# A change to a kernel

A Trainium2 kernel in raw Bass. Each change is traced through the code before it is run; then its result is given, and at the end why.

## The inputs

From the reference program:

~~~python
kernel_name = 'mk_seq_preln_d1_jaxref_r8_f1b352'
~~~

The reference program's inputs, by name, type and shape:

~~~text
L0_attn_x: float32 [8, 512, 128]
L0_attn_g: float32 [1]
L0_attn_uv_w: float32 [640, 128]
L0_attn_gamma: float32 [2, 128]
L0_attn_beta: float32 [2, 128]
L0_attn_w_rel: float32 [255]
L0_attn_o_w: float32 [128, 256]
L0_attn_res_scale: float32 [128]
L0_ffn_gamma: float32 [128]
L0_ffn_beta: float32 [128]
L0_ffn_Wr: float32 [128, 8]
L0_ffn_br: float32 [8]
L0_ffn_W1: float32 [8, 128, 512]
L0_ffn_b1: float32 [8, 512]
L0_ffn_W2: float32 [8, 512, 128]
L0_ffn_b2: float32 [8, 128]
~~~

## The kernel

This version passes the check below. Parts that the changes do not touch are left out, as marked.

~~~python
import concourse.bass as bass
from concourse import mybir
from contextlib import ExitStack
BATCH, L, D, S, E = 8, 512, 128, 128, 256
NE, F, TOPK = 8, 512, 2
P = 128
T = L // P
NT = BATCH * T
ROWS = BATCH * L
REGION = ROWS + P
SLOTS = NE * REGION + P
NSLOT = 16
FIRST, OLD = 5, 6
NA = FIRST * L * TOPK // P - (NE - 1)
NB0 = (FIRST * L * TOPK - NA * P + NE * (P - 1)) // P
NB1 = (OLD * L * TOPK - NA * P + NE * (P - 1)) // P
NB2 = ((OLD + 1) * L * TOPK - NA * P + NE * (P - 1)) // P
LV = 4
NBLK = ROWS * TOPK // P + NE - 1
NB = NBLK - NA
RW = D + 2
NOWHERE = ROWS * TOPK + 808
EPS = 1e-5
POOL_A, POOL0, ROPE, SOFT, TOP, POS = 9, 19, 4, 10, 6, 5
SEG_AT = 13
WARM, FILL = 10, 3
TABA, TAIL_AT, TABB = 16, 2, 23
HALF = S // 2
PARTS = ((0, 0), (0, 1), (1, 0))
MID_AT, XN_AT, ROUTER_AT, EXP_AT, PREFIX_AT, COUNT_AT = 2, 3, 5, 7, 8, 10
SCATTER_AT, TAILS_AT, ADD_AT, RES_AT = 11, 29, 52, 4
NLAST, OWN_AT = 4, 8
ADD_LATE_AT = 71
COPY_AT = 3
NPUT = NBLK - NLAST
WROW = F + D + T
def build_layer(nc, x, g, uv_w, gamma, beta, w_rel, o_w, res_scale, ffn_gamma, ffn_beta,
                Wr, br, W1, b1, W2, b2, rope_cos, rope_sin, out):
    f32, f32r, u32, i32 = mybir.dt.float32, mybir.dt.float32r, mybir.dt.uint32, mybir.dt.int32
    ALU = mybir.AluOpType
    ACT = mybir.ActivationFunctionType
    AX = mybir.AxisListType.X
    slots = nc.dram_tensor("slots", [SLOTS, RW], f32).ap()
    y2 = nc.dram_tensor("y2", [ROWS * TOPK, D], f32).ap()
    w_long = nc.dram_tensor("w_long", [1, 3 * P], f32).ap()
    c_long = nc.dram_tensor("c_long", [NE, D], f32).ap()
    NREL = w_rel.shape[1]
    ctx = ExitStack()
    with ctx:
        def sb(name, shape, dt=f32):
            return ctx.enter_context(nc.sbuf_tensor(name, shape, dt))
        def sem(name):
            return ctx.enter_context(nc.semaphore(name))
        def ps(name, shape):
            return ctx.enter_context(nc.psum_tensor(name, shape, f32))
        B_xT, B_m = ps("B_xT", [P, 512]), ps("B_m", [P, 512])
        B_uv, B_S, B_o = ps("B_uv", [P, 1024]), ps("B_S", [P, 2, 512]), ps("B_o", [P, 1024])
        B_T = (B_xT[:, 0:P], B_S[:, 0, 0:P])
        B_h = (B_uv[:, 0:F], B_uv[:, F:2 * F])
        B_y = (B_o[:, 0:D], B_o[:, 512:512 + D])
        ident = sb("ident", [P, P])
        flip = sb("flip", [P, P])
        ones = sb("ones", [P, P])
        before = sb("before", [P, P])
# ... lines 65 to 77 left out
        G = sb("G", [P, 2, 2 * P], f32r)
        w_last = sb("w_last", [P, 1])
        ident_r = sb("ident_r", [P, P], f32r)
        g_col = sb("g_col", [P, 1])
        gb_both = sb("gb_both", [P, 2, 2, 2])
        gb, gb_far = gb_both[:, 0], gb_both[:, 1]
        rope_tab = sb("rope_tab", [P, 2, L])
        cosT, sinT = rope_tab[:, 0, :], rope_tab[:, 1, :]
        rope_beta = sb("rope_beta", [P, 2, L])
        res_rep = sb("res_rep", [P, D])
        fg_col = sb("fg_col", [P, 1])
        fb_col = sb("fb_col", [P, 1])
        br_rep = sb("br_rep", [P, NE])
        wr_sb = sb("wr_sb", [P, NE])
        W1s = sb("W1s", [P, NE, WROW])
        W2s = sb("W2s", [P, NE * F])
        b1_rows = sb("b1_rows", [NE * T + 8, P])
        b1_min = sb("b1_min", [P, NE * T])
        b1_max = sb("b1_max", [P, NE * T])
        b2_rows = sb("b2_rows", [NE, D])
        c_rows = sb("c_rows", [NE, D])
        d_b1 = W1s[:, :, F:]
        x_all = sb("x_all", [P, NT, D])
        acc = sb("acc", [P, NT, D])
        b1_cols = acc[:, NT // 2:NT // 2 + 2, :].rearrange("p t d -> p (t d)").rearrange("p (i m) -> p i m", m=NE)
        st1 = sb("st1", [P, T, 6])
        mv1 = sb("mv1", [P, T, 2])
        c1 = sb("c1", [P, T])
        pw1 = sb("pw1", [P, 2, T])
        rs1 = sb("rs1", [P, 2, 2, T])
        rg = sb("rg", [P, T])
        mrg = sb("mrg", [P, T])
# ... lines 110 to 125 left out
        K = sb("K", [P, T, L])
# ... lines 127 to 179 left out
        xbT = sb("xbT", [P, 2, P])
        hT = K[:, 0:2, :]
        owner_i = sb("owner_i", [P, NLAST], i32)
        owner = sb("owner", [P, NLAST])
        token = sinT
        one_hot = (K[:, 2, :], K[:, 3, :], go[:, 0, :], go[:, 1, :])
        B_late = (B_xT[:, 0:D], B_S[:, 0, 0:D], B_S[:, 1, 0:D], B_m[:, 0:D])
        W1c = [b[:, :, :].rearrange("p k l -> p (k l)")[:, 0:WROW] for b in (t1, t2, qk, s_rel)]
        yd = sb("yd", [P, 2, D])
        yb = u2[:, :, :].rearrange("p q l -> p (q l)").rearrange("p (n d) -> p n d", n=NSLOT)
        fin = [x_all[:, b * T * TOPK:(b + 1) * T * TOPK, :].rearrange("p (t k) d -> p t k d", k=TOPK) for b in range(4)]
        fin += [w.rearrange("p k l -> p (k l)").rearrange("p (t k d) -> p t k d", t=T, k=TOPK)
                for w in (base2[:, :, :], th_v[:, :].rearrange("p (k l) -> p k l", k=2))]
        fin += [v2[:, q, :, :].rearrange("p t (k d) -> p t k d", k=TOPK) for q in range(2)]
        s_dve0, s_act0 = sem("setup_dve_step"), sem("table_loaded")
        s_ld_ow = sem("ow_loaded")
        s_ld_uvw, s_ld_b1, xs_rest, s_ld_skew = sem("uvw_loaded"), sem("b1_loaded"), sem("first_rows_scaled"), sem("skew_loaded")
        s_ld_sin, s_ld_cos = sem("sin_loaded"), sem("cos_loaded")
        s_w_row, s_ld_rep, s_ld_w1 = sem("bias_row_filled"), sem("rep_loaded"), sem("w1_loaded")
        s_ld_w2_first, s_ld_w2_next, s_ld_w2 = sem("w2_first_loaded"), sem("w2_next_loaded"), sem("w2_loaded")
        s_ld_b2 = sem("b2_loaded")
        s_ld_g, s_ld_affine, s_ld_last = sem("g_loaded"), sem("ffn_affine_loaded"), sem("last_bias_loaded")
        s_pool0 = sem("pool_constants")
        s_wT_ps, s_wT = sem("weights_transposed_psum"), sem("weights_transposed")
        s_b1_ps, s_b1 = sem("b1T_ps"), sem("b1T_step")
        s_c_ps, s_c_rows, s_c_out, s_d = sem("c_rows_ps"), sem("c_rows_ready"), sem("c_rows_stored"), sem("d_loaded")
        first_var, first_rstd = sem("first_mean_var"), sem("first_mean_rstd")
        x_loaded = sem("x_loaded")
        ln1_step, ln1_var, ln1_rstd = sem("ln1_step"), sem("ln1_var"), sem("ln1_rstd")
        mr1_ready, rg_ready, xs_ready, z_ready, res_step = sem("mr1_ready"), sem("rg_ready"), sem("xs_ready"), sem("z_ready"), sem("res_step")
        xT_ps, xT_ready, xT_split = sem("xT_ps"), sem("xT_ready"), sem("xT_split")
        proj_ps, silu_done = sem("proj_ps"), sem("silu_done")
        base_ready, beta_step, rope_step = sem("first_base_ready"), sem("rope_beta_step"), sem("rope_step")
        s_ps, k_step = sem("scores_ps"), sem("k_step")
        av_ps, gated, ow_ps, x1_ready = sem("av_ps"), sem("gated"), sem("ow_ps"), sem("x1_ready")
# ... lines 215 to 238 left out
        def after(eng, s, value):
            if not isinstance(value, int) or value > 0:
                eng.wait_ge(s, value)
        def tok(b):
            return bass.ds(b * T, T)
        def apart(eng):
            eng.sem_inc(takes_wait[eng.engine], 1)
        def pipeline(eng):
            def at(t):
                return [b if 0 <= b < BATCH else None for b in (t + 2, t + 1, t, t - 1)] + [t]
            for t in range(1, BATCH):
                yield at(t)
        def loads_of(n):
            return 16 * (n // NSLOT + 1)
        def puts_below(k, end):
            return 16 * len(range(k, end, NSLOT))
        def y2_rows(b):
            return y2[b * L * TOPK:(b + 1) * L * TOPK, :].rearrange("(t p k) d -> p t (k d)", p=P, k=TOPK)
        def out_rows(b):
            return out[b, :, :].rearrange("(t p) d -> p t d", p=P)
        def zero_tails(eng, experts):
            for e in experts:
                row = eng.value_load(tail_pos[0:1, e:e + 1], min_val=0, max_val=SLOTS - 2 * P)
                eng.dma_start(slots[bass.ds(row, P), :], zrow[:, :]).then_inc(tails, 16)
        @block.sync
        def _(sp):
            def load_x(b):
                if b > 0:
                    sp.wait_ge(x_loaded, 16 * b)
                sp.dma_start(x_all[:, b * T:(b + 1) * T, :],
                             x[b, :, :].rearrange("(t p) d -> p t d", p=P)).then_inc(x_loaded, 16)
            load_x(0)
            sp.dma_start(uvw_raw[:, :, :], uv_w.rearrange("(c p) d -> p c d", p=P)).then_inc(s_ld_uvw, 16)
            with nc.allow_non_contiguous_dma(reason="128 words each, once"):
                sp.dma_start(b1_rows[0:NE * T, :], b1.rearrange("e (c p) -> (e c) p", p=P)).then_inc(s_ld_b1, 16)
                for k, w in enumerate((gamma, beta)):
                    near, far = NE * T + 2 * k, NE * T + 4 + 2 * k
                    sp.dma_start(b1_rows[near:near + 2, :], w).then_inc(s_ld_b1, 16)
                    for lo, hi in ((0, HALF), (HALF, 0)):
                        sp.dma_start(b1_rows[far:far + 2, lo:lo + HALF], w[:, hi:hi + HALF]).then_inc(s_ld_b1, 16)
                sp.dma_start(g_col[:, :], g.partition_broadcast(P)).then_inc(s_ld_g, 16)
                def load_W2(lo, hi, loaded):
                    sp.dma_start(W2s[:, lo * F:hi * F].rearrange("p (e c d) -> p e c d", e=hi - lo, c=T),
                                 W2[lo:hi].rearrange("e (c p) d -> p e c d", p=P)).then_inc(loaded, 16)
                sp.dma_start(sinT, rope_sin).then_inc(s_ld_sin, 16)
                load_W2(0, 1, s_ld_w2_first)
                sp.dma_start(cosT, rope_cos).then_inc(s_ld_cos, 16)
                load_x(1)
                load_W2(1, 3, s_ld_w2_next)
                load_x(2)
                load_W2(3, NE, s_ld_w2)
                for rep, vector in ((res_rep, res_scale), (br_rep, br)):
                    sp.dma_start(rep[:, :], vector.partition_broadcast(P)).then_inc(s_ld_rep, 16)
                sp.dma_start(wr_sb[:, :], Wr).then_inc(s_ld_affine, 16)
                sp.dma_start(fg_col[:, :], ffn_gamma.rearrange("(d a) -> d a", a=1)).then_inc(s_ld_affine, 16)
                sp.dma_start(fb_col[:, :], ffn_beta.rearrange("(d a) -> d a", a=1)).then_inc(s_ld_affine, 16)
# ... lines 295 to 305 left out
            sp.wait_ge(s_c_out, 16)
            sp.dma_start(d_b1[:, :, 0:D], c_long.partition_broadcast(P)).then_inc(s_d, 16)
            def copy_rows(b):
                sp.wait_ge(xs2_ready, b + 1)
                after(sp, scattered[b % 2], 16 * TOPK * T * (b // 2))
                sp.dma_start(rows[:, b % 2, 1, :, 0:D], rows[:, b % 2, 0, :, 0:D]).then_inc(xn_copied[b % 2], 16)
            for b in range(BATCH - 2):
                copy_rows(b)
            def load_block(n):
                k = n % NSLOT
                row = sp.value_load(row_tab[0:1, n:n + 1], min_val=0, max_val=SLOTS - P)
                sp.dma_start(xb[:, k, :], slots[bass.ds(row, P), :]).then_inc(blk_loaded[k], 16)
            def load_results(b):
                sp.dma_start(fin[b].rearrange("p t k d -> p t (k d)"), y2_rows(b)).then_inc(fin_loaded[b], 16)
# ... lines 320 to 354 left out
            def last_load(eng, t):
                eng.dma_start(fin[BATCH - 1][:, t].rearrange("p k d -> p (k d)"),
                              y2_rows(BATCH - 1)[:, t, :]).then_inc(late_loaded[t], 16)
            def last_store(eng, t):
                eng.wait_ge(late_step, 2 * T + t + 1)
                eng.dma_start(out_rows(BATCH - 1)[:, t, :], acc[:, (BATCH - 1) * T + t, :]).then_inc(stored, 16)
# ... lines 361 to 370 left out
        def _(pool):
            pool.memset(ones[:, :], 1.0).then_inc(s_pool0, 1)
            pool.memset(ident[:, :], 0.0).then_inc(s_pool0, 1)
            pool.memset(eye8[:, :, :], 0.0).then_inc(s_pool0, 1)
            pool.memset(flip[:, :], 0.0).then_inc(s_pool0, 1)
            pool.memset(minus_half[:, :], -0.5).then_inc(s_pool0, 1)
            pool.wait_ge(s_pool0, 5)
            pool.affine_select(out=ident[:, :], in_=ident[:, :], compare_op=ALU.not_equal, fill=1.0,
                               base=0, pattern=[[-1, P]], channel_multiplier=1).then_inc(s_pool0, 1)
            pool.affine_select(out=before[:, :], in_=ones[:, :], compare_op=ALU.is_gt, fill=0.0,
# ... lines 381 to 400 left out
            def first_pow():
                pool.wait_ge(ln1_var, 1)
                pool.tensor_tensor(rs1[:, 0, 1, :], pw1[:, 1, :], minus_half[:, 0:T], ALU.pow).then_inc(ln1_rstd, 1)
            def first_pow_mean():
                pool.wait_ge(first_var, 1)
                pool.tensor_tensor(rs1[:, 0, 0, :], pw1[:, 0, :], minus_half[:, 0:T], ALU.pow).then_inc(first_rstd, 1)
            def bias_columns():
                ecm = [P, NE, T, NE]
                cols = b1_cols[:, :, :].rearrange("p (e c) m -> p e c m", c=T)
                pool.wait_ge(s_b1, 3)
                pool.tensor_tensor(cols, b1_min[:, :].rearrange("p (e c) -> p e c", c=T).unsqueeze(3).broadcast_to(ecm),
                                   eye8[:, :, :].unsqueeze(2).broadcast_to(ecm), ALU.mult).then_inc(s_b1, 1)
                pool.wait_ge(s_b1, 4)
                pool.tensor_tensor(b1_cols[:, :, :], b1_cols[:, :, :],
                                   b1_max[:, :].unsqueeze(2).broadcast_to([P, NE * T, NE]), ALU.add).then_inc(s_b1, 1)
            def ln1_pow(b, q):
                pool.wait_ge(ln1_var, b + 1)
                after(pool, z_ready, b - 1)
                pool.tensor_tensor(rs1[:, q % 2], pw1[:, :, :],
                                   minus_half[:, :].rearrange("p (a t) -> p a t", a=2),
                                   ALU.pow).then_inc(ln1_rstd, 1)
            def scale_z(b, q):
                pool.wait_ge(z_ready, b + 1)
                pool.tensor_tensor(z[:, q % 2], z[:, q % 2], res_rep[:, :].unsqueeze(1).broadcast_to([P, T, D]),
                                   ALU.mult).then_inc(res_step, 1)
            def add_x(b, q):
                pool.wait_ge(res_step, 2 * b + 1)
                after(pool, x1_ready, b)
                pool.tensor_tensor(res[:, :, :], z[:, q % 2], x_all[:, tok(b), :], ALU.add).then_inc(res_step, 1)
            def ln2_pow(b):
                pool.wait_ge(ln2_var, b + 1)
                pool.tensor_tensor(rs2[:, :, :], pw2[:, :, :],
                                   minus_half[:, :].rearrange("p (a t) -> p a t", a=2),
                                   ALU.pow).then_inc(ln2_rstd, 1)
            def scatter_tile(b, q, c):
                if c == 0:
                    pool.wait_ge(pos_step, POS * (b + 1))
                    pool.wait_ge(soft_step, SOFT * (b + 1))
                    pool.wait_ge(xn_copied[b % 2], 16 * (b // 2 + 1))
                pool.indirect_dma_start(
                    out=slots, out_offset=bass.IndirectOffsetOnAxis(ap=pos[:, q % 2, c:c + 1], axis=0),
                    in_=rows[:, q % 2, c // T, c % T, :], in_offset=None).then_inc(scattered[b % 2], 16)
            def scatter(b, q, tiles=range(TOPK * T)):
                for c in tiles:
                    scatter_tile(b, q, c)
# ... lines 446 to 474 left out
            def put(n):
                k = n % NSLOT
                pool.wait_ge(y_ready, n + 1)
                pool.indirect_dma_start(
                    out=y2, out_offset=bass.IndirectOffsetOnAxis(ap=xb[:, k, D:D + 1].bitcast(u32), axis=0),
                    in_=yb[:, k, :], in_offset=None, bounds_check=ROWS * TOPK - 1,
                    oob_is_err=False).then_inc(blk_stored[k], 16)
# ... lines 482 to 489 left out
        def _(act):
            act.dma_start(w_row[:, 0:NREL], w_rel).then_inc(s_ld_skew, 16)
            act.dma_start(ow_raw[:, :], o_w).then_inc(s_ld_ow, 16)
            act.wait_ge(s_pool0, 1)
            nc.scalar.activation(xnT[:, 0:1], ones[:, 0:1], ACT.Silu).then_inc(s_act0, 1)
            act.wait_ge(s_w_row, 1)
            act.dma_start(w_long, w_row[:, :]).then_inc(s_ld_skew, 16)
            with nc.allow_non_contiguous_dma(reason="512 words, once"):
                act.dma_start(w_last[:, :], w_rel[0, NREL - 1:NREL].partition_broadcast(P)).then_inc(s_ld_last, 16)
            act.wait_ge(s_ld_skew, 32)
            act.dma_start(w_skew[:, :], bass.AP(tensor=w_long.tensor, offset=0,
                                                ap=[[1, P], [1, 2 * P]])).then_inc(s_ld_skew, 16)
            def evac_xT(b, q):
                act.wait_ge(xT_ps, b + 1)
                after(act, proj_ps, 3 * b - 3)
                nc.scalar.activation(xT[:, q % 2, 0, :], B_xT[:, :], ACT.Copy).then_inc(xT_ready, 1)
            def silu(b, n, q):
                act.wait_ge(proj_ps, 3 * b + n + 1)
                if n == 0:
# ... lines 509 to 512 left out
                    for lo, hi in ((0, HALF), (HALF, 0)):
                        far = nc.scalar.activation(base2[lo:lo + HALF, 1, :], B_xT[hi:hi + HALF, :], ACT.Silu)
                    far.then_inc(silu_done, 1)
                    return
                if n == 1:
# ... lines 518 to 522 left out
            def evac_xnT(b):
                act.wait_ge(xnT_ps, b + 1)
                after(act, logit_ps, b)
                after(act, s_ld_affine, 0 if b else 48)
                nc.scalar.activation(xnT[:, :], B_m[:, :], ACT.Identity, bias=fb_col[:, :],
                                     scale=fg_col[:, :]).then_inc(xnT_ready, 1)
            def exps(b):
                act.wait_ge(soft_step, SOFT * b + 3)
                nc.scalar.activation(th[:, :, :], lm[:, :, :], ACT.Tanh, scale=0.5).then_inc(exp_done, 1)
            def weights_high():
                act.wait_ge(s_wT_ps, 1)
                nc.scalar.activation(uvT[:, 0, :], B_uv[:, 0:640], ACT.Copy).then_inc(s_wT, 1)
            def tile_affine(outs, ins, scale, bias, each=None, tiles=T):
                for t in range(tiles):
                    last = nc.scalar.activation(outs(t), ins(t), ACT.Identity, bias=bias[:, t:t + 1],
                                                scale=scale[:, t:t + 1])
                    if each is not None and t < tiles - 1:
                        last.then_inc(each, 1)
                return last
            def scaled_x(b, tiles=T):
                act.wait_ge(rg_ready, 2 * b + 2)
                after(act, xT_ps, b)
                apart(act)
                tile_affine(lambda t: xs[:, t, :], lambda t: x_all[:, bass.ds(b * T + t, 1), :].rearrange("p a d -> p (a d)"),
                            rg, mrg, xs_ready, tiles).then_inc(xs_ready, T + 1 - tiles)
            def first_norm(b, q):
                act.wait_ge(mr1_ready, b + 1)
                after(act, res_step, 2 * b - 2)
                apart(act)
                tile_affine(lambda t: z[:, q % 2, t, :], lambda t: x_all[:, bass.ds(b * T + t, 1), :].rearrange("p a d -> p (a d)"),
                            rs1[:, q % 2, 0, :], mr1[:, q % 2]).then_inc(z_ready, 1)
            def squares(b, j):
                act.wait_ge(s_ps, 4 * b + j + 1)
                after(act, k_step, 8 * b + 2 * j - 2)
                after(act, s_ld_last, 0 if b else 16)
                nc.scalar.activation(s_rel[:, j % 2, :], B_S[:, j % 2, :], ACT.Relu, bias=w_last[:, :]).then_inc(k_step, 1)
                if j == 0:
                    after(act, av_ps, b)
                act.wait_ge(k_step, 8 * b + 2 * j + 1)
                nc.scalar.activation(K[:, j, :], s_rel[:, j % 2, :], ACT.Square).then_inc(k_step, 1)
            def residual_of_ffn(i):
                act.wait_ge(sc2_ready, i // T + 1)
                act.wait_ge(xs2_ready, i // T + 1)
                nc.scalar.activation(acc[:, i, :], acc[:, i, :], ACT.Identity, bias=mr2[:, i:i + 1],
                                     scale=sc2[:, i:i + 1]).then_inc(acc_ready, 1)
            def weights_of(n):
                if n == 0:
                    act.wait_ge(tabA_step, TABA)
                    act.wait_ge(s_ld_w1, 16)
                    act.wait_ge(s_d, 16)
                if n == NA:
                    act.wait_ge(tabB_step, TABB)
                e = act.value_load(d_tab[0:1, n:n + 1], min_val=0, max_val=(NE - 1) * WROW)
                after(act, yd_ready, n - 3)
                nc.scalar.activation(W1c[n % 4], W1s[:, :, :].rearrange("p e w -> p (e w)")[:, bass.ds(e, WROW)],
                                     ACT.Copy).then_inc(W1c_ready, 1)
            def block_input(n):
                act.wait_ge(xbT_ps, n + 1)
                after(act, h_ps, n - 1)
                nc.scalar.activation(xbT[:, n % 2, :], B_T[n % 2], ACT.Identity, bias=fb_col[:, :],
                                     scale=fg_col[:, :]).then_inc(xbT_ready, 1)
            def weighted(n):
                act.wait_ge(yd_ready, n + 1)
                nc.scalar.activation(yb[:, n % NSLOT, :], yd[:, n % 2, :], ACT.Copy,
                                     scale=xb[:, n % NSLOT, D + 1:D + 2]).then_inc(y_ready, 1)
# ... lines 588 to 590 left out
            act.wait_ge(s_ld_sin, 16)
            act.wait_ge(beta_step, 1)
            nc.scalar.activation(rope_beta[:, 1, :], sinT, ACT.Copy, scale=gb_far[:, 1, 1:2]).then_inc(beta_step, 1)
            silu(0, 0, 0)
            silu(0, 1, 0)
# ... lines 596 to 640 left out
                if n == XN_AT:
                    evac_xnT(BATCH - 1)
                if n % 2 == 0 and RES_AT <= n < RES_AT + 2 * NT:
                    residual_of_ffn((n - RES_AT) // 2)
                if n == EXP_AT:
                    exps(BATCH - 1)
            for t in (1, 3):
                act.wait_ge(late_step, 2 * T + t + 1)
                act.dma_start(out_rows(BATCH - 1)[:, t, :], acc[:, (BATCH - 1) * T + t, :]).then_inc(stored, 16)
        @block.tensor
        def _(te):
            te.wait_ge(s_pool0, 1)
            for i in range(WARM):
                nc.tensor.matmul(B_S[:, 0, 0:P], ones[:, :], ones[:, :], start=True, stop=True)
            te.wait_ge(s_pool0, POOL_A)
            te.wait_ge(s_ld_b1, 16 * 7)
            rows_in = NE * T + 8
            nc.tensor.transpose(B_m[:, 0:rows_in], b1_rows[:, :], ident[0:rows_in, 0:rows_in]).then_inc(s_b1_ps, 1)
            te.wait_ge(s_ld_uvw, 16)
            for c in range(5):
                last = nc.tensor.transpose(B_uv[:, c * P:(c + 1) * P], uvw_raw[:, c, :], ident[:, :])
            last.then_inc(s_wT_ps, 1)
            def fill(count):
                for i in range(count):
                    nc.tensor.matmul(B_S[:, 0, 0:P], ones[:, :], ones[:, :], start=True, stop=True)
            def bias_window():
                te.wait_ge(s_ld_skew, 48)
                for s in range(2):
                    d = 1 - s
                    last = nc.tensor.matmul(B_o[:, s * P:(s + 1) * P], w_skew[:, d * P:(d + 1) * P], flip[:, :],
                                            start=True, stop=True)
                last.then_inc(s_wT_ps, 1)
            def weights_out():
                te.wait_ge(s_ld_ow, 16)
                for c in range(2):
                    last = nc.tensor.transpose(B_o[:, 512 + c * P:640 + c * P], ow_raw[:, c * P:(c + 1) * P], ident[:, :])
                last.then_inc(s_wT_ps, 1)
            def constant_rows(experts):
                if 0 in experts:
                    te.wait_ge(s_b1, 5)
                    te.wait_ge(s_ld_w2_first, 16)
                if 1 in experts:
                    te.wait_ge(s_ld_w2_next, 16)
                if 3 in experts:
                    te.wait_ge(s_ld_w2, 16)
                for e in experts:
                    for c in range(T):
                        i = e * T + c
                        nc.tensor.matmul(B_m[0:NE, P:2 * P], b1_cols[:, i, :], W2s[:, i * D:(i + 1) * D],
                                         start=(i == 0), stop=False)
                if NE - 1 in experts:
                    te.wait_ge(s_ld_b2, 16)
                    nc.tensor.matmul(B_m[0:NE, P:2 * P], ones[0:NE, 0:NE], b2_rows[:, :],
                                     start=False, stop=True).then_inc(s_c_ps, 1)
            def transpose_x(b):
                after(te, silu_done, 3 * b - 2)
                for t in range(T):
                    if b == 0 and t >= T // 2:
                        te.wait_ge(xs_rest, t - T // 2 + 1)
                    else:
                        te.wait_ge(xs_ready, T * b + t + 1)
                    last = nc.tensor.transpose(B_xT[:, t * P:(t + 1) * P], xs[:, t, :], ident[:, :])
                    if b == 0 and t < T - 1:
                        fill(1)
                last.then_inc(xT_ps, 1)
            def project_base(b, q):
                te.wait_ge(xT_split, b + 1)
                for k, (w_part, x_part) in enumerate(PARTS):
                    last = nc.tensor.matmul(B_xT[:, :], uvT[:, w_part, 4 * P:5 * P], xT[:, q % 2, x_part, :],
                                            start=(k == 0), stop=(k == len(PARTS) - 1))
                last.then_inc(proj_ps, 1)
            def project_u(b, q, halves=range(2)):
                after(te, silu_done, 3 * b)
                for c in halves:
                    for k, (w_part, x_part) in enumerate(PARTS):
                        last = nc.tensor.matmul(B_uv[:, c * 512:(c + 1) * 512], uvT[:, w_part, c * P:(c + 1) * P],
                                                xT[:, q % 2, x_part, :], start=(k == 0), stop=(k == len(PARTS) - 1))
                if 1 in halves:
                    last.then_inc(proj_ps, 1)
            def project_v(b, q):
                te.wait_ge(silu_done, 3 * b + 2)
                for t in range(T):
                    for k, (x_part, w_part) in enumerate(PARTS):
                        last = nc.tensor.matmul(B_uv[:, t * E:(t + 1) * E], xT[:, q % 2, x_part, t * P:(t + 1) * P],
                                                uvT[:, w_part, E:2 * E], start=(k == 0), stop=(k == len(PARTS) - 1))
                last.then_inc(proj_ps, 1)
            def scores(b, tiles=range(T)):
                if 0 in tiles:
                    te.wait_ge(rope_step, ROPE * (b + 1))
                for j in tiles:
                    if not isinstance(b, int) or 4 * b + j >= 2:
                        te.wait_ge(k_step, 8 * b + 2 * j - 3)
                    varies = (2 - j) * P
                    last = nc.tensor.matmul(B_S[:, j % 2, :], qk[:, 1, j * P:(j + 1) * P], qk[:, 0, :],
                                            start=True, stop=True)
                    if b == 0 and j == 0:
                        te.wait_ge(s_wT, 4)
                    if varies > 0:
                        for part in range(2):
                            last = nc.tensor.matmul(B_S[:, j % 2, L - varies:], ident_r[:, :], G[:, part, 0:varies],
                                                    start=False, stop=(part == 1), skip_group_check=True)
                    last.then_inc(s_ps, 1)
            def attend(b, q, tiles):
# ... lines 744 to 748 left out
                for j in tiles:
                    te.wait_ge(k_step, 8 * b + 2 * j + 2)
                    for c in range(2):
                        last = nc.tensor.matmul(B_o[:, c * 512:(c + 1) * 512], v2[:, q % 2, j, c * P:(c + 1) * P],
                                                K[:, j, :], start=(j == 0), stop=(j == T - 1))
                if T - 1 in tiles:
                    last.then_inc(av_ps, 1)
            def output(b):
                te.wait_ge(gated, b + 1)
                for t in range(T):
                    for c in range(2):
                        last = nc.tensor.matmul(B_o[:, t * P:(t + 1) * P], go[:, c, t * P:(t + 1) * P], owT[:, c, :],
                                                start=(c == 0), stop=(c == 1))
                last.then_inc(ow_ps, 1)
            def transpose_xn(b, q):
                after(te, pos_step, POS * (b - 1) + 1)
                if b == 0:
                    te.wait_ge(s_c_rows, 1)
                te.wait_ge(xs2_ready, b + 1)
                for t in range(T):
                    last = nc.tensor.transpose(B_m[:, t * P:(t + 1) * P], rows[:, q % 2, 0, t, 0:D], ident[:, :])
                last.then_inc(xnT_ps, 1)
            def router(b):
                te.wait_ge(xnT_ready, b + 1)
                for t in range(T):
                    last = nc.tensor.matmul(B_m[:, t * NE:(t + 1) * NE], xnT[:, t * P:(t + 1) * P], wr_sb[:, :],
                                            start=True, stop=True)
                last.then_inc(logit_ps, 1)
            def prefix(b):
                te.wait_ge(top_step, TOP * (b + 1))
                nc.tensor.matmul(B_m[:, 0:T * NE], before_r[:, :], sel[:, :, :], start=True, stop=False)
                nc.tensor.matmul(B_m[:, 0:T * NE], ones_r[:, :], before_tile[:, b % 2, :, :],
                                 start=False, stop=True).then_inc(prefix_ps, 1)
            def count(i, batches):
                te.wait_ge(pos_step, POS * batches)
                nc.tensor.matmul(B_m[:, 0:NE], ones_r[:, :], before_tile[:, batches % 2, 0, :],
                                 start=True, stop=True).then_inc(cnt_ps, 1)
            def block_rows(n):
                te.wait_ge(blk_loaded[n % NSLOT], loads_of(n))
                after(te, xbT_ready, n - 1)
                if n == 0:
                    te.wait_ge(silu_done, 3 * BATCH)
                if n == 1:
                    te.wait_ge(k_step, 8 * BATCH - 3)
                nc.tensor.transpose(B_T[n % 2], xb[:, n % NSLOT, 0:D], ident[:, :]).then_inc(xbT_ps, 1)
            def hidden(n):
                te.wait_ge(W1c_ready, n + 1)
                te.wait_ge(xbT_ready, n + 1)
                after(te, h_ready, n - 1)
                for c in range(T):
                    last = nc.tensor.matmul(B_h[n % 2][:, c * P:(c + 1) * P], W1c[n % 4][:, c * P:(c + 1) * P],
                                            xbT[:, n % 2, :], start=True, stop=True)
                last.then_inc(h_ps, 1)
            def expert_out(n):
                w = te.value_load(w_tab[0:1, n:n + 1], min_val=0, max_val=(NE - 1) * F)
                te.wait_ge(h_ready, n + 1)
                after(te, yd_ready, n - 1)
                if n == 0:
                    te.wait_ge(x1_ready, BATCH)
                for c in range(T):
                    last = nc.tensor.matmul(B_y[n % 2], hT[:, n % 2, c * P:(c + 1) * P],
                                            W2s[:, bass.ds(w + c * D, D)], start=(c == 0), stop=(c == T - 1))
                last.then_inc(y_ps, 1)
            def to_tokens(m):
                n = NPUT + m
                te.wait_ge(y_ready, n + 1)
                te.wait_ge(owner_step, 2 + m + 1)
                if m == 0:
                    te.wait_ge(xbT_ready, NBLK)
                    te.wait_ge(tabB_step, 1)
                for t in range(T):
                    last = nc.tensor.matmul(B_late[t], one_hot[m][:, t * P:(t + 1) * P], yb[:, n % NSLOT, :],
                                            start=(m == 0), stop=(m == NLAST - 1))
                    if m == NLAST - 1:
                        last.then_inc(late_ps, 1)
            fill(FILL)
            transpose_x(0)
            constant_rows((0,))
            te.wait_ge(s_wT, 2)
            project_base(0, 0)
            project_u(0, 0)
            bias_window()
            weights_out()
            constant_rows((1,))
            project_v(0, 0)
            scores(0)
            constant_rows((2, 3, 4))
            transpose_x(1)
            constant_rows((5, 6))
            project_base(1, 1)
            project_u(1, 1)
# ... lines 840 to 905 left out
        def _(dve):
            def chain(s, total, b):
                count = [0]
                def link(ins, wait=True):
                    count[0] += 1
                    assert count[0] <= total
                    ins.then_inc(s, 1)
                    if wait:
                        dve.wait_ge(s, total * b + count[0])
                return link
            tt, ts, stt = nc.vector.tensor_tensor, nc.vector.tensor_scalar, nc.vector.scalar_tensor_tensor
            cp, red = nc.vector.tensor_copy, nc.vector.tensor_reduce
            def scan_constants():
                dve.wait_ge(s_pool0, POOL_A)
                cp(ones_r[:, :], ones[:, :])
                cp(before_r[:, :], before[:, :])
                cp(ident_r[:, :], ident[:, :])
                ts(before_tile[:, 0, 0, :], ones[:, 0:NE], 0.0, None, ALU.mult).then_inc(s_dve0, 1)
            def bias_row():
                dve.wait_ge(s_ld_skew, 16)
                cp(w_row[:, NREL:], w_row[:, NREL - 1:NREL].broadcast_to([1, 3 * P - NREL])).then_inc(s_w_row, 1)
            def weights_low():
                dve.wait_ge(s_wT, 1)
                tt(uvT[:, 1, :], B_uv[:, 0:640], uvT[:, 0, :].bitcast(f32), ALU.subtract).then_inc(s_wT, 1)
            def weights_out():
                dve.wait_ge(s_wT_ps, 3)
                cp(owT[:, :, :], B_o[:, 512:768].rearrange("p (c d) -> p c d", c=2)).then_inc(s_wT, 1)
            def expert_bias():
                dve.wait_ge(s_b1_ps, 1)
                ts(d_b1[:, :, D:D + T], B_m[:, 0:NE * T].rearrange("p (e c) -> p e c", e=NE), -1.0, None,
                   ALU.mult).then_inc(s_b1, 1)
                ts(b1_min[:, :], B_m[:, 0:NE * T], 0.0, None, ALU.min).then_inc(s_b1, 1)
                ts(b1_max[:, :], B_m[:, 0:NE * T], 0.0, None, ALU.max).then_inc(s_b1, 1)
                cp(gb_both[:, :, :, :].rearrange("p a k s -> p (a k s)"), B_m[:, NE * T:NE * T + 8]).then_inc(beta_step, 1)
            def bias_window():
                dve.wait_ge(s_wT_ps, 2)
                dve.wait_ge(s_ld_last, 16)
                ts(G[:, 0, :], B_o[:, 0:2 * P], w_last[:, :], None, ALU.subtract).then_inc(s_wT, 1)
                dve.wait_ge(s_wT, 3)
                stt(G[:, 1, :], B_o[:, 0:2 * P], w_last[:, :], G[:, 0, :].bitcast(f32), ALU.subtract,
                    ALU.subtract).then_inc(s_wT, 1)
            def ln1_stats(b):
                link = chain(ln1_step, 3, b)
                dve.wait_ge(x_loaded, 16 * b + 16)
                for t in range(T):
                    last = nc.vector.bn_stats(st1[:, t, :], x_all[:, bass.ds(b * T + t, 1), :].rearrange("p a d -> p (a d)"))
                link(last)
                apart(dve)
                for t in range(T):
# ... lines 955 to 962 left out
            def first_apply():
                dve.wait_ge(ln1_rstd, 1)
                ts(rg[:, :], rs1[:, 0, 1, :], g_col[:, :], None, ALU.mult).then_inc(rg_ready, 1)
                dve.wait_ge(rg_ready, 1)
                stt(mrg[:, :], mv1[:, :, 0], -1.0, rg[:, :], ALU.mult, ALU.mult).then_inc(rg_ready, 1)
            def first_rows():
                dve.wait_ge(rg_ready, 2)
                apart(dve)
                for t in range(T // 2, T):
                    ts(xs[:, t, :], x_all[:, t, :], rg[:, t:t + 1], mrg[:, t:t + 1], ALU.mult, ALU.add).then_inc(xs_rest, 1)
            def first_mean():
                dve.wait_ge(first_rstd, 1)
                stt(mr1[:, 0], mv1[:, :, 0], -1.0, rs1[:, 0, 0, :], ALU.mult, ALU.mult).then_inc(mr1_ready, 1)
            def ln1_apply(b, q):
                dve.wait_ge(ln1_rstd, b + 1)
                after(dve, z_ready, b - 1)
                stt(mr1[:, q % 2], mv1[:, :, 0], -1.0, rs1[:, q % 2, 0, :], ALU.mult, ALU.mult).then_inc(mr1_ready, 1)
                after(dve, xs_ready, T * b)
                ts(rg[:, :], rs1[:, q % 2, 1, :], g_col[:, :], None, ALU.mult).then_inc(rg_ready, 1)
                dve.wait_ge(rg_ready, 2 * b + 1)
                stt(mrg[:, :], mv1[:, :, 0], -1.0, rg[:, :], ALU.mult, ALU.mult).then_inc(rg_ready, 1)
            def xT_rest(b, q):
                dve.wait_ge(xT_ready, b + 1)
                tt(xT[:, q % 2, 1, :], B_xT[:, :], xT[:, q % 2, 0, :].bitcast(f32), ALU.subtract).then_inc(xT_split, 1)
            def beta_sin():
                dve.wait_ge(beta_step, 1)
                dve.wait_ge(s_ld_sin, 16)
                ts(rope_beta[:, 0, :], sinT, gb_far[:, 1, 0:1], None, ALU.mult).then_inc(beta_step, 1)
            def beta_cos():
                dve.wait_ge(s_ld_cos, 16)
                dve.wait_ge(beta_step, 3)
                for k in range(2):
                    stt(rope_beta[:, k, :], cosT, gb[:, 1, k:k + 1], rope_beta[:, k, :], ALU.mult,
                        ALU.add).then_inc(beta_step, 1)
            def rope_near(b):
                dve.wait_ge(beta_step, 5)
                for k in range(2):
                    last = stt(t2[:, k, :], t1[:, 0, :], gb[:, 0, k:k + 1], rope_beta[:, k, :], ALU.mult, ALU.add)
                last.then_inc(rope_step, 1)
            def rope_far(b):
                after(dve, s_ps, 4 * b)
                dve.wait_ge(rope_step, ROPE * b + 3)
                for k in range(2):
                    last = stt(qk[:, k, :], t1[:, 1, :], gb_far[:, 0, k:k + 1], t2[:, k, :], ALU.mult, ALU.add)
                last.then_inc(rope_step, 1)
            def first_rope():
                dve.wait_ge(base_ready, 1)
                tt(t1[:, 0, :], base2[:, 0, :], cosT, ALU.mult).then_inc(rope_step, 1)
                dve.wait_ge(rope_step, 1)
                rope_near(0)
                dve.wait_ge(silu_done, 1)
                tt(t1[:, 1, :], base2[:, 1, :], sinT, ALU.mult).then_inc(rope_step, 1)
                rope_far(0)
            def rope_products(b):
                dve.wait_ge(silu_done, 3 * b + 1)
                dve.wait_ge(rope_step, ROPE * b)
                tt(t1[:, :, :], base2[:, :, :], rope_tab[:, :, :], ALU.mult).then_inc(rope_step, 2)
            def rope_sums(b):
                dve.wait_ge(rope_step, ROPE * b + 2)
                rope_near(b)
                rope_far(b)
            def gate(b, q):
                dve.wait_ge(av_ps, b + 1)
                after(dve, ow_ps, b)
                tt(go[:, :, :], B_o[:, :].rearrange("p (c l) -> p c l", c=2),
                   u2[:, q % 2, :].rearrange("p (c l) -> p c l", c=2), ALU.mult).then_inc(gated, 1)
            def ln2_stats(b):
# ... lines 1030 to 1032 left out
                x1 = acc[:, tok(b), :]
                stt(x1, B_o[:, 0:T * D].rearrange("p (t d) -> p t d", t=T), 1.0 / S, res[:, :, :],
                    ALU.mult, ALU.add).then_inc(x1_ready, 1)
                dve.wait_ge(x1_ready, b + 1)
# ... lines 1037 to 1045 left out
            def ln2_apply(b, q):
                dve.wait_ge(ln2_rstd, b + 1)
                ts(sc2[:, tok(b)], rs2[:, 0, :], 1.0, None, ALU.add)
                stt(mr2[:, tok(b)], mv2[:, :, 0], -1.0, rs2[:, 0, :], ALU.mult, ALU.mult).then_inc(sc2_ready, 1)
                after(dve, scattered[b % 2], 16 * TOPK * T * (b // 2))
                for t in range(T):
                    last = ts(rows[:, q % 2, 0, t, 0:D], acc[:, b * T + t, :], mv2[:, t, 0:1], rs2[:, 1, t:t + 1],
                              ALU.subtract, ALU.mult)
                last.then_inc(xs2_ready, 1)
# ... lines 1055 to 1068 left out
            def softmax(b, q, link):
                dve.wait_ge(exp_done, b + 1)
                link(ts(em[:, :, :], th[:, :, :], -1.0, 1.0, ALU.mult, ALU.add))
                link(nc.vector.reciprocal(em[:, :, :], em[:, :, :]))
                link(stt(ex[:, :, :], th[:, :, :], 1.0, em[:, :, :], ALU.add, ALU.mult))
                link(red(sm[:, :], ex[:, :, 0:NE], AX, ALU.add))
                link(nc.vector.reciprocal(ri[:, :], sm[:, :]))
                link(tt(rows[:, q % 2, :, :, D + 1:D + 2].rearrange("p k t a -> p t (k a)"), ex[:, :, NE:NE + TOPK],
                        ri[:, :].unsqueeze(2).broadcast_to([P, T, TOPK]), ALU.mult), wait=False)
            def top(b):
                link = chain(top_step, TOP, b)
                ktne = [P, TOPK, T, NE]
                link(cp(idf[:, :, :], i8[:, :, 0:TOPK].rearrange("p t k -> p k t")))
                link(tt(pick[:, :, :, :], iota8[:, :].unsqueeze(1).unsqueeze(1).broadcast_to(ktne),
                        idf[:, :, :].unsqueeze(3).broadcast_to(ktne), ALU.is_equal))
                link(tt(sel[:, :, :], pick[:, 0, :, :], pick[:, 1, :, :], ALU.add))
                return link
            def tiles_before(b, link):
                for t in range(T - 1):
                    link(tt(before_tile[:, b % 2, t + 1, :], before_tile[:, b % 2, t, :].bitcast(f32),
                            sel[:, t, :].bitcast(f32), ALU.add))
# ... lines 1090 to 1105 left out
                def tab(ins):
                    count[0] += 1
                    ins.then_inc(tabA_step, 1)
                    dve.wait_ge(tabA_step, count[0])
                    return count[0]
# ... lines 1111 to 1132 left out
            def segments():
                count = [0]
                def link(ins):
                    count[0] += 1
                    ins.then_inc(seg_known, 1)
                    dve.wait_ge(seg_known, count[0])
# ... lines 1139 to 1156 left out
                link(ts(nb_i[:, 2, :], cnt_i[:, 2, :], 7, None, ALU.arith_shift_right))
                link(cp(nb[:, 2, :], nb_i[:, 2, :]))
                link(tt(seg[:, 2 * NE:3 * NE], nb[:, 2, :], nb[:, 1, :], ALU.subtract))
                link(stt(seg_row[:, 3 * NE:], nb[:, 2, :], float(P), region8[:, :], ALU.mult, ALU.add))
                yield
            def last_residual(q):
                dve.wait_ge(z_ready, BATCH)
                tt(z[:, q % 2], z[:, q % 2], res_rep[:, :].unsqueeze(1).broadcast_to([P, T, D]),
                   ALU.mult).then_inc(res_step, 1)
                dve.wait_ge(res_step, 2 * BATCH - 1)
                tt(res[:, :, :], z[:, q % 2], x_all[:, tok(BATCH - 1), :], ALU.add).then_inc(res_step, 1)
            def table_b():
                count = [0]
                def tab(ins):
                    count[0] += 1
                    ins.then_inc(tabB_step, 1)
                    dve.wait_ge(tabB_step, count[0])
                    return count[0]
                pns = [P, NB, LV * NE]
                dve.wait_ge(cnt_ps, 4)
                tab(cp(cnt[:, :], B_m[:, 0:NE]))
                assert tab(tt(tail_pos[:, :], cnt[:, :], region8[:, :], ALU.add)) == TAIL_AT
                tab(ts(cnt_i[:, 0, :], cnt[:, :], float(P - 1), None, ALU.add))
                tab(ts(nb_i[:, 0, :], cnt_i[:, 0, :], 7, None, ALU.arith_shift_right))
                tab(cp(nb[:, 0, :], nb_i[:, 0, :]))
                tab(tt(seg[:, 3 * NE:], nb[:, 0, :], nb[:, 2, :], ALU.subtract))
                yield
# ... lines 1184 to 1209 left out
            def hidden_relu(n):
                dve.wait_ge(h_ps, n + 1)
                after(dve, y_ps, n - 1)
                if n == 0:
                    dve.wait_ge(av_ps, BATCH)
                tt(hT[:, n % 2, :].rearrange("p (c r) -> p c r", c=T), B_h[n % 2].rearrange("p (c r) -> p c r", c=T),
                   W1c[n % 4][:, F + D:F + D + T].unsqueeze(2).broadcast_to([P, T, P]), ALU.max).then_inc(h_ready, 1)
            def expert_sum(n):
                dve.wait_ge(y_ps, n + 1)
                after(dve, y_ready, n - 1)
                tt(yd[:, n % 2, :], B_y[n % 2], W1c[n % 4][:, F:F + D], ALU.add).then_inc(yd_ready, 1)
            def add_choice(i):
                b, k = i // TOPK, i % TOPK
                a = acc[:, b * T:(b + 1) * T, :]
                if k == 0:
                    dve.wait_ge(acc_ready, T * (b + 1))
                    dve.wait_ge(fin_loaded[b], 16)
                else:
                    dve.wait_ge(fin_step, i)
                tt(a, a, fin[b][:, :, k, :], ALU.add).then_inc(fin_step, 1)
            def owners():
                k = NPUT % NSLOT
                assert k + NLAST <= NSLOT
                for n in range(NPUT, NBLK):
                    dve.wait_ge(blk_loaded[n % NSLOT], loads_of(n))
                ts(owner_i[:, :], xb[:, k:k + NLAST, D:D + 1].rearrange("p n a -> p (n a)").bitcast(i32), 1, None,
                   ALU.arith_shift_right).then_inc(owner_step, 1)
                dve.wait_ge(owner_step, 1)
                cp(owner[:, :], owner_i[:, :]).then_inc(owner_step, 1)
                dve.wait_ge(owner_step, 2)
            def tokens_of(m):
                if m == 0:
                    dve.wait_ge(token_ready, 1)
                    dve.wait_ge(ow_ps, BATCH)
                tt(one_hot[m], token, owner[:, m:m + 1].broadcast_to([P, L]), ALU.is_equal).then_inc(owner_step, 1)
            bias_row()
            ln1_stats(0)
            scan_constants()
            expert_bias()
            dve.wait_ge(s_ld_g, 16)
            first_apply()
            first_rows()
            weights_low()
            beta_sin()
            xT_rest(0, 0)
            beta_cos()
            first_mean()
            first_rope()
            bias_window()
            weights_out()
            ln1_stats(1)
            ln1_apply(1, 1)
            ln1_stats(2)
            xT_rest(1, 1)
            ln1_apply(2, 2)
            rope_products(1)
            rope_sums(1)
            dve.wait_ge(s_c_ps, 1)
            cp(c_rows[:, :], B_m[0:NE, P:2 * P]).then_inc(s_c_rows, 1)
            xT_rest(2, 2)
            gate(0, 0)
# ... lines 1271 to 1350 left out
_INS = ["L0_attn_x", "L0_attn_g", "L0_attn_uv_w", "L0_attn_gamma", "L0_attn_beta", "L0_attn_w_rel",
        "L0_attn_o_w", "L0_attn_res_scale", "L0_ffn_gamma", "L0_ffn_beta", "L0_ffn_Wr", "L0_ffn_br",
        "L0_ffn_W1", "L0_ffn_b1", "L0_ffn_W2", "L0_ffn_b2"]
def rope_tables():
    import numpy as np
    inv_freq = np.float32(10000.0) ** (np.arange(HALF, dtype=np.float32) / np.float32(HALF))
    angle = (np.arange(L, dtype=np.float32)[None, :] * inv_freq[:, None]).astype(np.float64)
    cos, sin = np.cos(angle).astype(np.float32), np.sin(angle).astype(np.float32)
    return np.concatenate([cos, cos]), np.concatenate([-sin, sin])
def kernel(**inputs):
# ... lines 1361 to 1367 left out
    args = [nc.dram_tensor(name, a.shape, mybir.dt.from_np(a.dtype), kind="ExternalInput").ap()
            for name, a in arrays.items()]
    out = nc.dram_tensor("out", (BATCH, L, D), mybir.dt.float32, kind="ExternalOutput").ap()
# ... lines 1371 to 1374 left out
~~~

## The check

Each version is built for the chip and then run in the instruction-level simulator with its race detector on. The run must end, and the outputs must be finite and agree with the reference within bounds. A version can fail by a data race, a semaphore race, a deadlock, NaN or inf, wrong values, a read of memory that it has not written, or a refusal by the build. The simulator fills memory that was never written with NaN and refuses most reads of bytes that still belong to an earlier tile.

## Change 1, to the kernel above

~~~diff
--- before.py
+++ after.py
@@ -91,7 +91,8 @@
         wr_sb = sb("wr_sb", [P, NE])
         W1s = sb("W1s", [P, NE, WROW])
         W2s = sb("W2s", [P, NE * F])
-        b1_rows = sb("b1_rows", [NE * T + 8, P])
+        b1_rows = sb("b1_rows", [NE * T, P])
+        gb_rows = sb("gb_rows", [8, P])
         b1_min = sb("b1_min", [P, NE * T])
         b1_max = sb("b1_max", [P, NE * T])
         b2_rows = sb("b2_rows", [NE, D])
@@ -192,7 +193,7 @@
                 for w in (base2[:, :, :], th_v[:, :].rearrange("p (k l) -> p k l", k=2))]
         fin += [v2[:, q, :, :].rearrange("p t (k d) -> p t k d", k=TOPK) for q in range(2)]
         s_dve0, s_act0 = sem("setup_dve_step"), sem("table_loaded")
-        s_ld_ow = sem("ow_loaded")
+        s_ld_ow, s_ld_gb, s_gb_ps = sem("ow_loaded"), sem("gamma_beta_loaded"), sem("gamma_beta_ps")
         s_ld_uvw, s_ld_b1, xs_rest, s_ld_skew = sem("uvw_loaded"), sem("b1_loaded"), sem("first_rows_scaled"), sem("skew_loaded")
         s_ld_sin, s_ld_cos = sem("sin_loaded"), sem("cos_loaded")
         s_w_row, s_ld_rep, s_ld_w1 = sem("bias_row_filled"), sem("rep_loaded"), sem("w1_loaded")
@@ -272,10 +273,9 @@
             with nc.allow_non_contiguous_dma(reason="128 words each, once"):
                 sp.dma_start(b1_rows[0:NE * T, :], b1.rearrange("e (c p) -> (e c) p", p=P)).then_inc(s_ld_b1, 16)
                 for k, w in enumerate((gamma, beta)):
-                    near, far = NE * T + 2 * k, NE * T + 4 + 2 * k
-                    sp.dma_start(b1_rows[near:near + 2, :], w).then_inc(s_ld_b1, 16)
+                    sp.dma_start(gb_rows[2 * k:2 * k + 2, :], w).then_inc(s_ld_gb, 16)
                     for lo, hi in ((0, HALF), (HALF, 0)):
-                        sp.dma_start(b1_rows[far:far + 2, lo:lo + HALF], w[:, hi:hi + HALF]).then_inc(s_ld_b1, 16)
+                        sp.dma_start(gb_rows[4 + 2 * k:6 + 2 * k, lo:lo + HALF], w[:, hi:hi + HALF]).then_inc(s_ld_gb, 16)
                 sp.dma_start(g_col[:, :], g.partition_broadcast(P)).then_inc(s_ld_g, 16)
                 def load_W2(lo, hi, loaded):
                     sp.dma_start(W2s[:, lo * F:hi * F].rearrange("p (e c d) -> p e c d", e=hi - lo, c=T),
@@ -653,9 +653,8 @@
             for i in range(WARM):
                 nc.tensor.matmul(B_S[:, 0, 0:P], ones[:, :], ones[:, :], start=True, stop=True)
             te.wait_ge(s_pool0, POOL_A)
-            te.wait_ge(s_ld_b1, 16 * 7)
-            rows_in = NE * T + 8
-            nc.tensor.transpose(B_m[:, 0:rows_in], b1_rows[:, :], ident[0:rows_in, 0:rows_in]).then_inc(s_b1_ps, 1)
+            te.wait_ge(s_ld_b1, 16)
+            nc.tensor.transpose(B_m[:, 0:NE * T], b1_rows[:, :], ident[0:NE * T, 0:NE * T]).then_inc(s_b1_ps, 1)
             te.wait_ge(s_ld_uvw, 16)
             for c in range(5):
                 last = nc.tensor.transpose(B_uv[:, c * P:(c + 1) * P], uvw_raw[:, c, :], ident[:, :])
@@ -821,6 +820,8 @@
                                             start=(m == 0), stop=(m == NLAST - 1))
                     if m == NLAST - 1:
                         last.then_inc(late_ps, 1)
+            te.wait_ge(s_ld_gb, 16 * 6)
+            nc.tensor.transpose(B_m[:, NE * T:NE * T + 8], gb_rows[:, :], ident[0:8, 0:8]).then_inc(s_gb_ps, 1)
             fill(FILL)
             transpose_x(0)
             constant_rows((0,))
@@ -936,6 +937,8 @@
                    ALU.mult).then_inc(s_b1, 1)
                 ts(b1_min[:, :], B_m[:, 0:NE * T], 0.0, None, ALU.min).then_inc(s_b1, 1)
                 ts(b1_max[:, :], B_m[:, 0:NE * T], 0.0, None, ALU.max).then_inc(s_b1, 1)
+            def both_affines():
+                dve.wait_ge(s_gb_ps, 1)
                 cp(gb_both[:, :, :, :].rearrange("p a k s -> p (a k s)"), B_m[:, NE * T:NE * T + 8]).then_inc(beta_step, 1)
             def bias_window():
                 dve.wait_ge(s_wT_ps, 2)
@@ -1250,6 +1253,7 @@
             first_apply()
             first_rows()
             weights_low()
+            both_affines()
             beta_sin()
             xT_rest(0, 0)
             beta_cos()
~~~

### Trace

1. The diff, hunk by hunk.
 - `b1_rows` shrinks from [40, P] to [32, P], and `gb_rows` [8, P] f32 is new (512 bytes per partition).
 - Semaphores `s_ld_gb` and `s_gb_ps` are new.
 - SP: the six gamma/beta loads go to `gb_rows` and increment `s_ld_gb`; `s_ld_b1` keeps one load.
 - PE: the first transpose writes `B_m[:, 0:32]` after `s_ld_b1` reaches 16.
 - PE: a second transpose, just before `fill(FILL)`, writes `B_m[:, 32:40]` after `s_ld_gb` reaches 96 and increments `s_gb_ps`.
 - DVE: the `cp` into `gb_both` leaves `expert_bias` for `both_affines`, which waits `s_gb_ps` 1.
 - DVE: `both_affines()` is called after `weights_low()` and before `beta_sin()`.

2. Loads and their count. For k = 0 the near load fills rows 0:2, and the two half loads fill rows 4:6 in columns 0:64 and 64:128. For k = 1 they are rows 2:4 and rows 6:8. All 8 rows by 128 columns are written. That is 3 loads for each of 2 vectors, so 6 increments of 16 make 96, and `te.wait_ge(s_ld_gb, 16 * 6)` needs all of them. No partial count is waited on, so mixed completions cannot satisfy it early. On `s_ld_b1` the single printed load gives 16, matching the new wait. The layout is the old one: rows 32:34 gamma near, 34:36 beta near, 36:38 gamma far, 38:40 beta far became 0:2, 2:4, 4:6, 6:8, and their columns in `B_m` stay 32 to 39.

3. Operand legality. The second transpose takes 8 input partitions starting at 0, with `ident[0:8, 0:8]`, and gives output [128, 8] in f32. Identity size equals the contraction size, and the 8 columns lie inside one bank. `ident` is complete, since `te.wait_ge(s_pool0, POOL_A)` precedes on the same queue. The first transpose uses 32 rows and `ident[0:32, 0:32]`. Both are legal forms.

4. Space. `b1_rows` costs 512 bytes per partition whatever its row count, so the growth is the 512 bytes of `gb_rows`. The full total cannot be formed, as many allocations are left out; the growth is small.

5. Can the wait chain hang? The second transpose waits only on SP loads, which SP issues early without waiting on PE. `both_affines` waits `s_gb_ps`, which PE raises before `fill(FILL)`, with no DVE-produced wait in front of it. `weights_low` waits `s_wT` 1 from ACT's `weights_high`, which follows `s_wT_ps` from the five transposes. `beta_sin` waits `beta_step` 1, now raised by the line just before it. ACT's `act.wait_ge(beta_step, 1)` is also met. No cycle appears.

6. PSUM bank of `B_m`. Its shape is [P, 512] f32, 2048 bytes, so exactly one bank; columns 0:32, 32:40 and 128:256 share it. The Trainium skill's PSUM page says a TensorE write and a VectorE read in one bank and quadrant must not overlap in time, whether or not the columns are disjoint. All transposes here write 128 partitions, hence all four quadrants.

7. Question: is the second transpose ordered against the reads in `expert_bias`? DVE does `dve.wait_ge(s_b1_ps, 1)`, met by the first transpose alone. It then reads `B_m[:, 0:NE * T]` three times (the -1.0 multiply into `d_b1`, the min, the max), each incrementing `s_b1`.
 PE, after raising `s_b1_ps`, runs `te.wait_ge(s_ld_uvw, 16)`, five transposes into `B_uv`, then `te.wait_ge(s_ld_gb, 96)` and the write of `B_m[:, 32:40]`. None of these waits is raised by DVE.
 PE's first wait on `s_b1` is `te.wait_ge(s_b1, 5)` in `constant_rows((0,))`, which comes after the second transpose. In the other direction DVE waits `s_gb_ps` only in `both_affines`, after the three reads. So nothing orders the write against the reads. In the old code one transpose did everything before `s_b1_ps`, so the two could not meet. This is an open bank conflict.

8. Question: is the moved `cp` ordered against the next PE write of that bank? `both_affines` reads `B_m[:, 32:40]` after `first_apply`, `first_rows` and `weights_low` on DVE. On PE, `transpose_x(0)` waits `xs_ready` for the first two tiles and `xs_rest` 1 and 2 for the others; `first_rows` raises `xs_rest` before the moved `cp`.
 Then `constant_rows((0,))` waits `s_b1` 5 and `s_ld_w2_first` 16. `s_b1` gets 3 from `expert_bias` and 2 from Pool's `bias_columns`, none of them after the `cp`. Its matmuls write `B_m[0:NE, P:2 * P]`, partitions 0 to 7, in quadrant 0 of the same bank. The wait `te.wait_ge(s_wT, 2)` follows only afterwards, and even that increment comes from `weights_low`, before the `cp`.
 Before the change, the `cp` stood ahead of `first_rows` in the DVE queue, so `xs_rest` 2 came from a later DVE instruction. Now the read is behind it and uncovered. A second unordered pair.

9. Data of the two transposes. Their columns are disjoint, and transposes overwrite, so values would be right if timing kept them apart. `constant_rows` starts its group with `start=(i == 0)` at columns 128:256, clearing bits only and not data, so columns 32:40 keep their values.

10. Other readers. `rope_near`, `beta_cos` and ACT's `rope_beta` write all wait on `beta_step` counts 1, 3 or 5, and the order of increments is unchanged: the `cp`, then `beta_sin` and ACT, then two from `beta_cos`. `gb_both` is therefore written before use.

11. Weighing. Loads, shapes, counts and space hold. The first meeting is between the second transpose's write to `B_m` and the three `expert_bias` reads, which no semaphore separates in either direction; the moved `cp` against `constant_rows((0,))` is a later pair of the same kind. Neither depends on a left-out line, since the PE and DVE sequences concerned are printed. The expected failure is a race reported on the `B_m` bank.

Verdict before the run: it fails with a data race (chance of passing: 5 in 100).

### Result

The version failed with a data race.

~~~text
PsumBankConflict: PSUM bank conflict (core 0): PE WRITE(B_m) and the earlier DVE READ(B_m) both use PSUM bank 1, partitions 0-31, and nothing orders them: the earlier instruction is DVE instruction #19 and engine PE is only synchronized with DVE instructions through #0.
Prior Instruction I-8113 : DVE TensorScalarPtr out=[dt.float32@b1_max_set:[[32, 128], [1, 32]]] in=[dt.float32@B_m_set:[[512, 128], [1, 32]], 0] op0=AluOpType.max reverse0=False op1=AluOpType.bypass reverse1=False apply_transpose=False is_tensor_scalar_addr=False is_scalar_tensor_tensor=False is_tensor_tensor_scan=False negate_second_output=False  update:S[b1T_step]++1
Current Instruction I-3995 :  PE Matmult wait:S[gamma_beta_loaded]>=96 out=[dt.float32@B_m_set+32:[[512, 128], [1, 8]]] in=[dt.float32@ident_set:[[128, 8], [1, 8]], dt.float32@gb_rows_set:[[128, 8], [1, 128]]] start_tensor_calc=True stop_tensor_calc=True is_transpose=True tile_size=(32, 128) tile_position=(0, 0)  update:S[gamma_beta_ps]++1
~~~

## Trying a fix

Step 7 found this: PE's `gb_rows` transpose, writing `B_m` columns 32:40, meets DVE's third `expert_bias` read, the max into `b1_max`. PE must wait for `s_b1` 3. Step 8's slip needs mending too: `constant_rows((0,))` must wait for the moved `cp`, through `beta_step` 1.

~~~diff
--- before.py
+++ after.py
@@ -678,4 +678,5 @@
                 if 0 in experts:
                     te.wait_ge(s_b1, 5)
+                    te.wait_ge(beta_step, 1)
                     te.wait_ge(s_ld_w2_first, 16)
                 if 1 in experts:
@@ -822,4 +823,5 @@
                         last.then_inc(late_ps, 1)
             te.wait_ge(s_ld_gb, 16 * 6)
+            te.wait_ge(s_b1, 3)
             nc.tensor.transpose(B_m[:, NE * T:NE * T + 8], gb_rows[:, :], ident[0:8, 0:8]).then_inc(s_gb_ps, 1)
             fill(FILL)
~~~

Both pairs on the `B_m` bank become ordered, and later increments of `s_b1` and `beta_step` follow the counted ones. The new risk is a deadlock: `expert_bias` needs only `s_b1_ps`, while the `cp` needs `s_gb_ps` and `s_wT` 1, whose printed PE producers come before the new waits. ACT's call of `weights_high` is left out, but likely needs nothing later. Passing is likely. Chance of passing: 90 in 100.

The patched version passed the check.

The run confirms that both waits build and end without a race; it was not run on a chip. It cures the fault: the second transpose now comes after the `expert_bias` reads, and the matmuls of `constant_rows((0,))` come after the `cp`. No run tested the `beta_step` wait alone; calling `both_affines()` right after `expert_bias()` could replace it. "needs only `s_b1_ps`" is false: DVE's queue first waits `s_ld_skew`, `x_loaded` and `s_pool0`. ACT raises `s_wT` 1, on PE's `s_wT_ps`. "whose printed PE producers come before the new waits" is false too: `s_gb_ps` is raised by the transpose right behind the new `s_b1` wait, and only the `beta_step` wait comes after it. No cycle follows, since `expert_bias` does not need `s_gb_ps`. Ahead of the `cp`, DVE's queue also waits `s_ld_g` and `ln1_rstd`, which Pool raises from a call that is not printed. ACT's order was guessed.

## Why change 1 failed

`B_m` fills one bank, so disjoint columns do not help. The rule is in the Trainium skill's PSUM page: two engines on one bank and quadrant must be kept apart. In the original kernel one transpose wrote all 40 columns before `s_b1_ps`, and PE's next printed write of the bank waits `s_b1` 5.

A chip can be harmed: by that page an overlap in time raises `PSUM_COLLISION`, and colliding reads mostly return wrong data. Whether these two overlap there is not run.

The trace in hindsight. The trace's verdict was right, and step 7 decided it. The counts of steps 2 and 10 hold.

Step 8's second pair, the moved `cp` against `constant_rows((0,))`, was not reported by the failing run, and the patched version orders it without a run that shows it alone. It rests in part on left-out lines, since `s_b1` 5 passes through Pool and the call of `bias_columns` is not printed; step 11's "Neither depends on a left-out line" overlooks that. The space doubt of step 4 is answered by the patched version, which keeps `gb_rows` and builds.

To carry over. When one PSUM write that a semaphore covered is split in two, check the later write against every access by another engine in the same bank and quadrants, whatever the columns. When a read moves later in its queue, check it against the next write of that bank too. In each case look for a wait that puts one after the other; its count may be raised by the earlier access or by something ordered after it.
